# A change to a kernel

A Trainium2 kernel in raw Bass. Each change is traced through the code before it is run; then its result is given, and at the end why.

## The inputs

From the reference program:

~~~python
kernel_name = 'mk_xattn_seq_d4_seqx_r2_4af5ff'
~~~

The reference program's inputs, by name, type and shape:

~~~text
x: float32 [2, 2048, 512]
ctx_2048: float32 [2, 77, 1024]
mask_S_fk1: float32 [2048]
mask_S_fk0: float32 [2048]
L0_xattn_Wq: float32 [512, 1024]
L0_xattn_Wk: float32 [1024, 1024]
L0_xattn_Wv: float32 [1024, 1024]
L0_xattn_Wo: float32 [1024, 512]
L0_xattn_bo: float32 [512]
L0_xattn_token_indices_A: int32 [2]
L0_xattn_token_indices_B: int32 [2]
L1_xattn_wq: float32 [512, 512]
L1_xattn_wk: float32 [1024, 128]
L1_xattn_wv: float32 [1024, 128]
L1_xattn_wo: float32 [512, 512]
L1_xattn_norm_w: float32 [512]
L2_xattn_Wq: float32 [512, 1024]
L2_xattn_Wk: float32 [1024, 1024]
L2_xattn_Wv: float32 [1024, 1024]
L2_xattn_Wo: float32 [1024, 512]
L2_xattn_bo: float32 [512]
L2_xattn_token_indices_A: int32 [2]
L2_xattn_token_indices_B: int32 [2]
L3_xattn_wq: float32 [512, 512]
L3_xattn_wk: float32 [1024, 128]
L3_xattn_wv: float32 [1024, 128]
L3_xattn_wo: float32 [512, 512]
L3_xattn_norm_w: float32 [512]
~~~

## The kernel

This version passes the check below. Parts that the changes do not touch are left out, as marked.

~~~python
from contextlib import ExitStack
import numpy as np
import concourse.bass as bass
from concourse import mybir
ALU = mybir.AluOpType
ACT = mybir.ActivationFunctionType
X = mybir.AxisListType.X
F32 = mybir.dt.float32
F32R = mybir.dt.float32r
I32 = mybir.dt.int32
P = 128
ROUNDS = 2
BATCH, ROWS, C = 2, 2048, 512
TOK, CTX = 77, 1024
HEADS = 16
DENSE_D, GROUP_D, KV_HEADS = 64, 32, 4
INNER = HEADS * DENSE_D
KEYS = HEADS * TOK
TILES = ROWS // P
CT, XT = C // P, CTX // P
PAIRS = INNER // P
CHUNKS = -(-KEYS // P)
# ... lines 23 to 32 left out
GROUP_SCALE = float(np.float32(1.0) / np.sqrt(GROUP_D).astype(np.float32))
S_BANKS = [(0, 6), (6, 6), (12, 4)]
T_BANKS = [(0, 4), (4, 4), (8, 2)]
def rows_of(c):
    return min(P, KEYS - c * P)
def pairs_of(c):
    return range(c * P // (2 * TOK), (c * P + rows_of(c) - 1) // (2 * TOK) + 1)
# ... lines 40 to 48 stand in the diff
    with ctx:
        def sem(name):
            return ctx.enter_context(nc.semaphore(name))
        def sb(name, shape, dt=F32, scope=ctx):
            return scope.enter_context(nc.sbuf_tensor(name, shape, dt))
        ident = sb("ident", [P, P])
# ... lines 55 to 61 stand in the diff
        x_ring = sb("x_ring", [P, TILES, C])
        wst = [sb("wst0", [P, XT, C])]
        with ExitStack() as s:
            wst.append(sb("wst1", [P, XT, C], F32, s))
        with ExitStack() as s:
            qt_hi = sb("qt_hi", [P, 2, CT, 2 * P], F32R, s)
            qt_lo = sb("qt_lo", [P, 2, CT, 2 * P], F32R, s)
        sb("wst1_place", [P, XT, C])
        small = sb("small", [P, 88])
        banks = ctx.enter_context(nc.psum_tensor("banks", [P, 8, BANK], F32))
        with ExitStack() as s:
            kt_hi = sb("kt_hi", [P, CT, KEYS], F32R, s)
            kt_lo = sb("kt_lo", [P, CT, KEYS], F32R, s)
            vt_hi = sb("vt_hi", [P, CHUNKS, C], F32R, s)
            vt_lo = sb("vt_lo", [P, CHUNKS, C], F32R, s)
        with ExitStack() as s:
            gq_hi = sb("gq_hi", [P, CT, C], F32R, s)
            gq_lo = sb("gq_lo", [P, CT, C], F32R, s)
            go_hi = sb("go_hi", [P, CT, C], F32R, s)
            go_lo = sb("go_lo", [P, CT, C], F32R, s)
# ... lines 82 to 101 stand in the diff
            pt_hi = sb("pt_hi", [P, CHUNKS, P], F32R, s)
            pt_lo = sb("pt_lo", [P, CHUNKS, P], F32R, s)
# ... lines 104 to 117 stand in the diff
            gpt_hi = sb("gpt_hi", [P, CHUNKS, 2 * P], F32R, s)
            gpt_lo = sb("gpt_lo", [P, CHUNKS, 2 * P], F32R, s)
            xn = sb("xn", [P, 2, C], F32, s)
        with ExitStack() as s:
# ... lines 122 to 128 stand in the diff
        g_sum = [small[:, 16:32], small[:, 0:16]]
        g_rcp_of = [small[:, 32:48], small[:, 56:72]]
        g_row_max = small[:, 72:88]
        ssq = small[:, 48:50]
# ... lines 133 to 135 left out
        x_mid = nc.dram_tensor("x_mid", [BATCH, TILES, P, C], F32, kind="Internal").ap()
        const_in = sem("const_in")
        passed = sem("passed")
        stage_done = sem("stage_done")
        x_there = sem("x_there")
        x_in = [sem(f"x_in{i}") for i in range(TILES)]
        x_out = [sem(f"x_out{i}") for i in range(TILES)]
        xs_ready = sem("xs_ready")
        x_updated = sem("x_updated")
        w_in = [sem("w_in0"), sem("w_in1")]
# ... lines 146 to 153 stand in the diff
        d_shifted, d_exp, d_sum, d_rcp = sem("d_shifted"), sem("d_exp"), sem("d_sum"), sem("d_rcp")
        d_probs, d_bo_added = sem("d_probs"), sem("d_bo_added")
        d_pt_raw, d_pt_hi, d_pt_lo = sem("d_pt_raw"), sem("d_pt_hi"), sem("d_pt_lo")
        d_out = sem("d_out")
        consts_raw = sem("consts_raw")
        g_proj, kv_hi, kv_lo = sem("g_proj"), sem("kv_hi"), sem("kv_lo")
        k_spread, k_built = sem("k_spread"), sem("k_built")
        v_spread, v_built = sem("v_spread"), sem("v_built")
        wq_hi, wq_lo, wo_hi, wo_lo = sem("wq_hi"), sem("wq_lo"), sem("wo_hi"), sem("wo_lo")
        exponent_set = sem("exponent_set")
        g_sq, g_var, g_rms, g_xn = sem("g_sq"), sem("g_var"), sem("g_rms"), sem("g_xn")
        g_xt_raw, g_xt_hi, g_xt_lo = sem("g_xt_raw"), sem("g_xt_hi"), sem("g_xt_lo")
        g_q, g_qt_hi, g_qt_lo = sem("g_q"), sem("g_qt_hi"), sem("g_qt_lo")
        g_scores, g_max, g_shifted, g_exp = sem("g_scores"), sem("g_max"), sem("g_shifted"), sem("g_exp")
        g_sum_done, g_rcp, g_probs = sem("g_sum_done"), sem("g_rcp"), sem("g_probs")
# ... lines 169 to 175 stand in the diff
            eng.sem_inc(passed, 1)
        def sweep(eng, first, last, loops, step):
            i = first
            for lo, hi in loops:
# ... lines 180 to 189 left out
        def there(i, d, lo=0, n=TILES):
            return not isinstance(i, int) or lo <= i + d < n
        def duo(m, d):
            return there(m, d, 0, ALL_DUOS)
        def product(pe, dst, pairs, first=True, last=True, check=True):
            n = 3 * len(pairs)
            at = 0
            for (a_hi, a_lo), (b_hi, b_lo) in pairs:
                for a, b in ((a_hi, b_hi), (a_hi, b_lo), (a_lo, b_hi)):
                    mm = pe.matmul(dst, a, b, start=first and at == 0, stop=last and at == n - 1,
# ... lines 200 to 232 stand in the diff
                    mm = pe.transpose(banks[:, 6, ct * P:(ct + 1) * P], xs[:, u % 2, ct * P:(ct + 1) * P], ident[:, :])
                mm.then_inc(d_xt_raw, 1)
# ... lines 235 to 240 stand in the diff
                            pe.wait_ge(d_pt_lo, 3 * g - 8 + k)
                        for c in range(c0, c0 + ncs):
# ... lines 243 to 250 stand in the diff
                        if there(i, -1):
                            pe.wait_ge(d_biased, 3 * g - 2 + k)
                        cols = slice(h0 * TOK, (h0 + nh) * TOK)
                        product(pe, banks[:, k, 0:nh * TOK],
                                [((xt_hi[:, u % 2, ct, :], xt_lo[:, u % 2, ct, :]), (kt_hi[:, ct, cols], kt_lo[:, ct, cols]))
                                 for ct in range(CT)]).then_inc(d_scores, 1)
# ... lines 257 to 263 stand in the diff
                            pe.wait_ge(d_pt_lo, 3 * g - 5 + c // 4)
                        r = rows_of(c)
# ... lines 266 to 282 stand in the diff
                for b in range(BATCH):
                    for kt in range(XT):
                        mm = pe.matmul(banks[0:TOK, 3 + b, 0:P], ctx_sb[:, kt, b * TOK:(b + 1) * TOK], wv[:, kt, :],
                                       start=kt == 0, stop=kt == XT - 1)
                    mm.then_inc(g_proj, 1)
# ... lines 288 to 293 left out
            def spread_v(b):
                pe.wait_ge(kv_lo, 3 * rnd + 3)
                if b == 0:
                    pe.wait_ge(k_built, KV_HEADS * rnd + 1)
                for n in range(V_LOADS):
                    bank, at = v_load(b, n)
                    if at >= V_BANKS:
# ... lines 301 to 307 stand in the diff
                d = d0 + m
                for k, (h0, nh) in enumerate(S_BANKS):
                    if side == 0 and duo(m, -1):
                        pe.wait_ge(g_shifted, 6 * d - 2 + k)
                    if side == 1:
                        pe.wait_ge(g_shifted, 6 * d + 1 + k)
                    for grp in range(h0 // 4, -(-(h0 + nh) // 4)):
                        lo, hi = max(h0, 4 * grp), min(h0 + nh, 4 * grp + 4)
                        cols = slice((lo - 4 * grp) * TOK, (hi - 4 * grp) * TOK)
                        own = slice(side * P, (side + 1) * P)
                        mm = product(pe, banks[:, k, (lo - h0) * TOK:(hi - h0) * TOK],
                                     [((qt_hi[:, u % 2, grp, own], qt_lo[:, u % 2, grp, own]),
                                       (gk[:, grp, 0, u // DUOS, cols], gk[:, grp, 1, u // DUOS, cols]))])
                    mm.then_inc(g_scores, 1)
            def turn_probs(t, side, before):
                pe.wait_ge(g_probs, t + 1)
                for k, (c0, ncs) in enumerate(T_BANKS):
                    if before:
                        pe.wait_ge(g_pt_lo, 3 * t - 2 + k)
                    for c in range(c0, c0 + ncs):
                        mm = pe.transpose(banks[0:rows_of(c), 3 + k, (c - c0) * P:(c - c0 + 1) * P],
                                          g_pr[:, side, c * P:c * P + rows_of(c)], ident[:, :])
                    mm.then_inc(g_pt_raw, 1)
            def step(m, u):
# ... lines 332 to 341 left out
                if duo(m, 1):
# ... lines 343 to 346 left out
                    for g in range(KV_HEADS):
                        if g % 2 == 0 and duo(m, -2):
                            pe.wait_ge(x_updated, a0 + 2 * m - 3 + g // 2)
                        mm = product(pe, banks[:, 6 + g // 2, g % 2 * 2 * P:(g % 2 + 1) * 2 * P],
# ... lines 351 to 358 left out
                if duo(m, -1):
                    pe.wait_ge(g_pt_lo, 6 * d)
                    for g in range(KV_HEADS):
# ... lines 362 to 366 left out
                        mm = product(pe, banks[:, 6 + g // 2, g % 2 * 2 * P:(g % 2 + 1) * 2 * P],
# ... lines 368 to 377 left out
                if duo(m, 2):
# ... lines 379 to 381 left out
                    for side in range(2):
                        for ct in range(CT):
                            mm = pe.transpose(banks[:, side, ct * P:(ct + 1) * P], xn[:, side, ct * P:(ct + 1) * P], ident[:, :])
                        mm.then_inc(g_xt_raw, 1)
                if duo(m, -1):
# ... lines 387 to 389 left out
                    for side in range(2):
                        own = slice(side * P, (side + 1) * P)
                        product(pe, banks[:, 6 + side, :], [((ot_hi[:, ct, own], ot_lo[:, ct, own]), (go_hi[:, ct, :], go_lo[:, ct, :]))
                                                            for ct in range(CT)]).then_inc(g_out, 1)
# ... lines 394 to 399 left out
        def of_round(w, rnd):
            return w[bass.ds(rnd, 1)].rearrange("r (t p) n -> p (r t) n", p=P)
        def dense_project_act(act, rnd):
            parts = [of_round(w, rnd)[:, :, q * C:(q + 1) * C] for w in (d_wk, d_wv) for q in range(2)]
            parts += [of_round(d_wq_t, rnd), of_round(d_wo, rnd)]
            act.dma_start(wst[0][:, :, :], parts[0]).then_inc(w_in[0], 16)
            act.dma_start(wst[1][:, :, :], parts[1]).then_inc(w_in[1], 16)
            for dst, src in ((tok_sb, token_c), (idx_i, d_idx[bass.ds(rnd, 1)].rearrange("r p n -> p (r n)")),
                             (m_sb[:, 0, :], mask_a), (m_sb[:, 1, :], mask_b),
                             (bo_sb, d_bo[bass.ds(rnd, 1)].rearrange("r p n -> p (r n)"))):
                act.dma_start(dst[:, :], src).then_inc(aux_in, 16)
            for n in range(4):
                for t in range(4 * n, 4 * n + 4):
                    act.wait_ge(proj_done, 16 * rnd + t + 1)
# ... lines 414 to 420 stand in the diff
                    act.wait_ge(d_scores, 3 * (g0 + i) - 3)
                act.activation(xt_hi[:, u % 2, :, :].rearrange("p t n -> p (t n)"), banks[:, 6, :],
                               ACT.Copy).then_inc(d_xt_hi, 1)
            def step(i, u):
                g = g0 + i
                if there(i, -2):
                    if there(i, -3):
                        act.wait_ge(d_out, g - 2)
# ... lines 429 to 441 stand in the diff
            full = ncs if rows_of(c0 + ncs - 1) == P else ncs - 1
            ins = act.activation(dst[:, c0:c0 + full, :], banks[:, bank, 0:full * P].rearrange("p (c n) -> p c n", n=P), ACT.Copy)
            if full < ncs:
                c, r = c0 + full, rows_of(c0 + full)
                ins = act.activation(dst[0:r, c, :], banks[0:r, bank, full * P:ncs * P], ACT.Copy)
            return ins
        def rest_of_probs(dve, k, bank, hi, lo):
            c0, ncs = T_BANKS[k]
            full = ncs if rows_of(c0 + ncs - 1) == P else ncs - 1
            at = slice(c0, c0 + full)
            ins = dve.tensor_tensor(lo[:, at, :], banks[:, bank, 0:full * P].rearrange("p (c n) -> p c n", n=P),
                                    hi[:, at, :].bitcast(F32), ALU.subtract)
            if full < ncs:
                c, r = c0 + full, rows_of(c0 + full)
                ins = dve.tensor_tensor(lo[0:r, c, :], banks[0:r, bank, full * P:ncs * P],
# ... lines 457 to 462 left out
        def group_act(act, rnd, x0):
# ... lines 464 to 471 left out
            def step(m, u):
# ... lines 473 to 504 left out
                if duo(m, 3):
                    act.wait_ge(g_rms, d + 4)
                    act.sem_inc(passed, 1)
                    for side in range(2):
                        ins = act.activation(xn[:, side, :], ring(m, u, 6 + side), ACT.Copy, scale=rms[:, side:side + 1])
# ... lines 510 to 515 left out
            act.activation(k1[:, 0, :], banks[:, 2, 0:BATCH * TOK], ACT.Copy).then_inc(kv_hi, 1)
            for b in range(BATCH):
                act.wait_ge(g_proj, 3 * rnd + b + 2)
                act.activation(v1[0:TOK, b, 0, :], banks[0:TOK, 3 + b, 0:P], ACT.Copy).then_inc(kv_hi, 1)
            step(-2, -2)
            act.activation(go_hi[:, :, :], wst[0][:, 4:8, :], ACT.Copy).then_inc(wo_hi, 1)
            sweep(act, -1, ALL_DUOS, DUO_LOOPS, step)
        BIAS_LINKS = 20
        def bias_dve(dve, rnd):
            links = 0
            def linked(ins):
                nonlocal links
                links += 1
                ins.then_inc(bias_link, 1)
                dve.wait_ge(bias_link, BIAS_LINKS * rnd + links)
            dve.wait_ge(aux_in, 80 * rnd + 80)
# ... lines 532 to 538 left out
            linked(dve.tensor_scalar(m_sb[:, :, :], m_sb[:, :, :], -1.0, 1.0, ALU.mult, ALU.add))
            def outer(dst, s, n):
                mask = m_sb[:, s, :].unsqueeze(2).broadcast_to([P, TILES, TOK])
                token = hot[:, n, :].unsqueeze(1).broadcast_to([P, TILES, TOK])
                return dve.tensor_tensor(dst[:, :, :], mask, token, ALU.mult)
            outer(bias8, 0, 0)
            linked(outer(bias_b, 1, 2))
# ... lines 546 to 580 stand in the diff
                                  xt_hi[:, u % 2, :, :].rearrange("p t n -> p (t n)").bitcast(F32), ALU.subtract).then_inc(d_xt_lo, 1)
            def step(i, u):
                g = g0 + i
                pr = probs[:, u % 2, :]
                if there(i, -3):
                    dve.wait_ge(d_out, g - 2)
                    dve.wait_ge(d_bo_added, g - 2)
                    dve.tensor_tensor(slot(i - 3), banks[:, 7, :], slot(i - 3), ALU.add).then_inc(x_updated, 1)
                if there(i, -2):
# ... lines 590 to 597 stand in the diff
                        dve.wait_ge(d_scores, 3 * g + k + 1)
                        dve.tensor_tensor(heads3(pr[:, h0 * TOK:(h0 + nh) * TOK], nh), heads3(banks[:, k, 0:nh * TOK], nh),
                                          bias.unsqueeze(1).broadcast_to([P, nh, TOK]), ALU.add).then_inc(d_biased, 1)
                if there(i, 1, 1):
                    xt_rest(i + 1, u + 1)
                if there(i, 0):
                    wide = heads3(pr, HEADS)
                    dve.wait_ge(d_biased, 3 * g + 3)
                    dve.tensor_reduce(row_max, wide, X, ALU.max).then_inc(d_max, 1)
                    dve.wait_ge(d_max, g + 1)
                    dve.tensor_tensor(wide, wide, row_max.unsqueeze(2).broadcast_to([P, HEADS, TOK]),
                                      ALU.subtract).then_inc(d_shifted, 1)
                    dve.wait_ge(d_exp, g + 1)
                    dve.tensor_reduce(row_sum, wide, X, ALU.add).then_inc(d_sum, 1)
                    dve.wait_ge(d_sum, g + 1)
                    dve.reciprocal(row_rcp, row_sum).then_inc(d_rcp, 1)
# ... lines 614 to 619 stand in the diff
            def build_v(b):
                for n in range(V_LOADS):
                    bank, at = v_load(b, n)
                    dve.wait_ge(v_spread, BATCH * V_LOADS * rnd + at + 1)
                    for c in (2 * n, 2 * n + 1):
                        r = rows_of(c)
                        rows = banks[0:r, bank, c % 2 * 2 * P:(c % 2 + 1) * 2 * P].rearrange("p (a n) -> p a n", a=2)
                        for g in range(KV_HEADS):
# ... lines 628 to 630 left out
                            ins = dve.tensor_tensor(gv[0:r, b, s0, :, :].rearrange("p a (r n) -> p a r n", r=4),
# ... lines 632 to 634 left out
                    ins.then_inc(v_built, 1)
            def shift(t, side):
                for k, (h0, nh) in enumerate(S_BANKS):
# ... lines 638 to 642 left out
                    dve.tensor_tensor(heads3(g_pr[:, side, h0 * TOK:(h0 + nh) * TOK], nh), scores,
                                      top.unsqueeze(2).broadcast_to([P, nh, TOK]), ALU.subtract).then_inc(g_shifted, 1)
# ... lines 645 to 655 left out
            def q_rest(d, u, half_of):
                dve.wait_ge(g_qt_hi, 2 * d + 3 + half_of)
                own = slice(2 * half_of, 2 * half_of + 2)
                dve.tensor_tensor(qt_lo[:, (u + 1) % 2, own, :], two_groups(banks[:, 6 + half_of, :], 2),
                                  qt_hi[:, (u + 1) % 2, own, :].bitcast(F32), ALU.subtract).then_inc(g_qt_lo, 1)
            def step(m, u):
# ... lines 662 to 676 left out
                if duo(m, -1):
                    for half_of in range(2):
                        own = slice(2 * half_of, 2 * half_of + 2)
# ... lines 680 to 690 left out
                if duo(m, -1):
                    for side in range(2):
                        dve.wait_ge(g_out, 2 * d - 1 + side)
                        own = ring(m, u, side - 2)
# ... lines 695 to 716 left out
        def group_pool(pool, rnd):
            d0 = rnd * ALL_DUOS
            def normalise(t, side):
                pool.wait_ge(g_rcp, t + 1)
                wide = heads3(g_pr[:, side, :], HEADS)
                pool.tensor_tensor(wide, wide, g_rcp_of[side].unsqueeze(2).broadcast_to([P, HEADS, TOK]),
                                   ALU.mult).then_inc(g_probs, 1)
            def step(m, u):
# ... lines 725 to 728 left out
                if duo(m, 3):
# ... lines 730 to 732 left out
                    pool.sem_inc(passed, 1)
                    pool.tensor_scalar(mean_sq, ssq, 1.0 / C, EPS, ALU.mult, ALU.add).then_inc(g_var, 1)
# ... lines 735 to 739 left out
            pool.sem_inc(passed, 1)
            pool.tensor_tensor(go_lo[:, :, :], wst[0][:, 4:8, :], go_hi[:, :, :].bitcast(F32), ALU.subtract).then_inc(wo_lo, 1)
# ... lines 742 to 744 left out
        def _(pe):
            pe.wait_ge(const_in, 16 * 5)
            with pe.Fori(0, ROUNDS) as rnd:
                for n in range(4):
                    pe.wait_ge(w_in[n % 2], 48 * rnd + 16 * (n // 2 + 1))
                    for m in range(4):
                        t = 4 * n + m
                        if t >= 8:
                            pe.wait_ge(proj_read, 16 * rnd + t - 7)
                        for kt in range(XT):
# ... lines 755 to 768 stand in the diff
            act.activation(select[:, :], select_raw[:, :], ACT.Copy)
# ... lines 770 to 831 stand in the diff
            for dst, src in ((ident[:, :], ident_c), (half[:, :], half_c), (quarter[:, :], quarter_c), (member[:, :, :], member_c)):
                sp.dma_start(dst, src).then_inc(const_in, 16)
            sp.dma_start(select_raw[:, :], select_c).then_inc(consts_raw, 16)
            sp.dma_start(spread_raw[:, :], spread_c).then_inc(consts_raw, 16)
            x_t = x.rearrange("b (t p) n -> b t p n", p=P)
            out_t = out.rearrange("b (t p) n -> b t p n", p=P)
            sp.wait_ge(w_in[0], 48)
            for i in range(TILES):
                sp.dma_start(x_ring[:, i, :], x_t[0, i]).then_inc(x_in[i], 16)
            def announce(i, s):
                sp.wait_ge(x_in[i], 16 * s + 16)
                sp.sem_inc(x_there, 1)
            for i in range(TILES - AHEAD):
                announce(i, 0)
            def stage(s, dst, src, src_ready=None):
                def load(i):
                    sp.wait_ge(x_out[i], 16 * s + 16)
                    sp.dma_start(x_ring[:, i, :], src[i]).then_inc(x_in[i], 16)
                for i in range(TILES):
                    sp.wait_ge(x_updated, TILES * s + i + 1)
                    sp.dma_start(dst[i], x_ring[:, i, :]).then_inc(x_out[i], 16)
# ... lines 853 to 862 left out
            with sp.Fori(1, ROUNDS * 2 - 1) as t:
                stage(2 * t, x_mid[0], x_mid[1])
                stage(2 * t + 1, x_mid[1], x_mid[0])
            stage(ROUNDS * 4 - 2, out_t[0], x_mid[1])
            stage(ROUNDS * 4 - 1, out_t[1], None)
            for i in range(TILES):
# ... lines 869 to 875 stand in the diff
            member[:, FIRST_SLOT[g] + n] = (c * P + rows[:, None]) // TOK == 4 * g + np.arange(4)
    return {
        "ident_c": np.eye(P, dtype=np.float32),
# ... lines 879 to 885 stand in the diff
    }
def kernel(**inputs):
    import concourse.bacc as bacc
    from concourse.bass_utils import run_bass_kernel_spmd as run
    a = {k: np.asarray(v) for k, v in inputs.items()}
    def both(name):
        return np.stack([a[f"L{n}_xattn_{name}"] for n in (0, 2)])
# ... lines 893 to 921 left out
~~~

## The check

Each version is built for the chip and then run in the instruction-level simulator with its race detector on. The run must end, and the outputs must be finite and agree with the reference within bounds. A version can fail by a data race, a semaphore race, a deadlock, NaN or inf, wrong values, a read of memory that it has not written, or a refusal by the build. The simulator fills memory that was never written with NaN and refuses most reads of bytes that still belong to an earlier tile.

## Change 1, to the kernel above

~~~diff
--- before.py
+++ after.py
@@ -40,9 +40,11 @@
 GROUP_CHUNKS = [range(g * 4 * TOK // P, ((g + 1) * 4 * TOK - 1) // P + 1) for g in range(KV_HEADS)]
 FIRST_SLOT = [sum(len(x) for x in GROUP_CHUNKS[:g]) for g in range(KV_HEADS + 1)]
 SLOTS = FIRST_SLOT[KV_HEADS]
-WINDOW = 3 * P
 def window_start(p):
     return p * 2 * TOK // P * P
+WINDOW_AT = [0]
+for _p in range(PAIRS):
+    WINDOW_AT.append(WINDOW_AT[-1] + (-(-(_p + 1) * 2 * TOK // P)) * P - window_start(_p))
 def build(nc, x, ctx_t, mask_a, mask_b, d_wq_t, d_wk, d_wv, d_wo, d_bo, d_idx,
           g_wq, g_wk, g_wv, g_wo, g_norm, ident_c, half_c, quarter_c, member_c, select_c, spread_c, token_c, out):
     ctx = ExitStack()
@@ -55,7 +57,7 @@
         half = sb("half", [P, 2])
         quarter = sb("quarter", [P, 4])
         member = sb("member", [P, SLOTS, 4])
-        select = sb("select", [TOK, KEYS], F32R)
+        select = sb("select", [TOK, TOK + P], F32R)
         spread = sb("spread", [P, KV_HEADS * P], F32R)
         norm_sb = sb("norm_sb", [P, CT])
         ctx_sb = sb("ctx_sb", [P, XT, BATCH * TOK])
@@ -82,20 +84,27 @@
             gk = sb("gk", [P, KV_HEADS, 2, BATCH, 4 * TOK], F32R, s)
             gv = sb("gv", [P, BATCH, SLOTS, 2, P], F32R, s)
         with ExitStack() as s:
-            select_raw = sb("select_raw", [TOK, KEYS], F32, s)
+            select_raw = sb("select_raw", [TOK, TOK + P], F32, s)
             spread_raw = sb("spread_raw", [P, KV_HEADS * P], F32, s)
+            tok_sb = sb("tok_sb", [P, TOK], F32, s)
+            idx_i = sb("idx_i", [P, 4], I32, s)
+            idx_f = sb("idx_f", [P, 8], F32, s)
+            hot = sb("hot", [P, 8, TOK], F32, s)
+            bias_b = sb("bias_b", [P, TILES, TOK], F32, s)
+            m_sb = sb("m_sb", [P, 2, TILES], F32, s)
         sb("tables_place", [P, 2 * CT * KEYS + 2 * CHUNKS * C])
         with ExitStack() as s:
             bias8 = sb("bias8", [P, TILES, TOK], F32, s)
             bo_sb = sb("bo_sb", [P, C], F32, s)
             k_t = sb("k_t", [P, PAIRS, BATCH * TOK], F32, s)
             v_t = sb("v_t", [P, PAIRS, BATCH * TOK], F32, s)
+            k_bd = sb("k_bd", [P, PAIRS, 2 * TOK], F32, s)
         with ExitStack() as s:
             ot_hi = sb("ot_hi", [P, CT, 2 * P], F32R, s)
             ot_lo = sb("ot_lo", [P, CT, 2 * P], F32R, s)
             g_pr = sb("g_pr", [P, 2, KEYS], F32, s)
             squares = sb("squares", [P, 2, C], mybir.dt.bfloat16, s)
-        sb("layer_place", [P, 2 * CT * 2 * P + 2 * KEYS + C + 16])
+        sb("layer_place", [P, TILES * TOK + C + 2 * PAIRS * BATCH * TOK + PAIRS * 2 * TOK])
         with ExitStack() as s:
             xt_hi = sb("xt_hi", [P, 2, CT, P], F32R, s)
             xt_lo = sb("xt_lo", [P, 2, CT, P], F32R, s)
@@ -104,14 +113,8 @@
             probs = sb("probs", [P, 2, KEYS], F32, s)
             xs = sb("xs", [P, 2, C], F32, s)
         with ExitStack() as s:
-            k_bd = sb("k_bd", [P, PAIRS, 2 * TOK], F32, s)
-            v_bd = sb("v_bd", [P, PAIRS, WINDOW], F32, s)
-            tok_sb = sb("tok_sb", [P, TOK], F32, s)
-            idx_i = sb("idx_i", [P, 4], I32, s)
-            idx_f = sb("idx_f", [P, 8], F32, s)
-            hot = sb("hot", [P, 8, TOK], F32, s)
-            bias_b = sb("bias_b", [P, TILES, TOK], F32, s)
-            m_sb = sb("m_sb", [P, 2, TILES], F32, s)
+            sb("before_probs", [P, 2 * 2 * CT * P + 2 * CHUNKS * P], F32, s)
+            v_bd = sb("v_bd", [P, WINDOW_AT[PAIRS]], F32, s)
         with ExitStack() as s:
             gxt_hi = sb("gxt_hi", [P, CT, 2 * P], F32R, s)
             gxt_lo = sb("gxt_lo", [P, CT, 2 * P], F32R, s)
@@ -122,7 +125,7 @@
             sb("gxt_place", [P, 2 * CT * 2 * P], F32, s)
             k1 = sb("k1", [P, 2, BATCH * TOK], F32R, s)
             v1 = sb("v1", [P, BATCH, 2, P], F32R, s)
-        sb("work_place", [P, 2 * CT * 2 * P + 2 * CHUNKS * 2 * P + 2 * C + 16])
+        sb("work_place", [P, 2 * CT * 2 * P + 2 * CHUNKS * 2 * P + 2 * C])
         row_max = small[:, 0:16]
         row_sum = small[:, 16:32]
         row_rcp = small[:, 32:48]
@@ -146,8 +149,9 @@
         gw_in = sem("gw_in")
         aux_in = sem("aux_in")
         proj_done, proj_read = sem("proj_done"), sem("proj_read")
-        bd_ready, zero_done = sem("bd_ready"), sem("zero_done")
-        tab_done, tab_hi, tab_lo = sem("tab_done"), sem("tab_hi"), sem("tab_lo")
+        kbd_ready, vbd_ready, zero_done = sem("kbd_ready"), sem("vbd_ready"), sem("zero_done")
+        kt_raw, kt_hi_made, kt_lo_made = sem("kt_raw"), sem("kt_hi_made"), sem("kt_lo_made")
+        vt_raw, vt_hi_made, vt_lo_made = sem("vt_raw"), sem("vt_hi_made"), sem("vt_lo_made")
         bias_link = sem("bias_link")
         d_xt_raw, d_xt_hi, d_xt_lo = sem("d_xt_raw"), sem("d_xt_hi"), sem("d_xt_lo")
         d_scores, d_biased, d_max = sem("d_scores"), sem("d_biased"), sem("d_max")
@@ -169,7 +173,7 @@
         g_pt_raw, g_pt_hi, g_pt_lo = sem("g_pt_raw"), sem("g_pt_hi"), sem("g_pt_lo")
         g_o, g_ot_hi, g_ot_lo = sem("g_o"), sem("g_ot_hi"), sem("g_ot_lo")
         g_out = sem("g_out")
-        STAGES = 6
+        STAGES = 2
         def stage_end(eng, rnd, n):
             eng.drain().then_inc(stage_done, 1)
             eng.wait_ge(stage_done, 4 * STAGES * rnd + 4 * (n + 1))
@@ -200,33 +204,33 @@
                                    skip_group_check=not check)
                     at += 1
             return mm
-        GROUPS = CT * len(S_BANKS) + CHUNKS
-        def dense_tables_pe(pe, rnd, b):
-            base = (rnd * BATCH + b) * GROUPS
-            pe.wait_ge(w_in[0], 48 * rnd + 48)
-            pe.wait_ge(bd_ready, (rnd * BATCH + b) * 9 + 1)
-            n = 0
-            for ct in range(CT):
-                for k, (h0, nh) in enumerate(S_BANKS):
-                    if n >= 8:
-                        pe.wait_ge(tab_lo, base + n - 7)
-                    for p in range(h0 // 2, (h0 + nh) // 2):
-                        at = (p - h0 // 2) * 2 * TOK
-                        mm = pe.matmul(banks[:, n % 8, at:at + 2 * TOK], wst[0][:, p, ct * P:(ct + 1) * P],
-                                       k_bd[:, p, :], start=True, stop=True)
-                    mm.then_inc(tab_done, 1)
-                    n += 1
-            pe.wait_ge(w_in[1], 48 * rnd + 48)
-            pe.wait_ge(bd_ready, (rnd * BATCH + b) * 9 + 9)
+        GROUPS = [(ct, h0, nh) for ct in range(CT) for h0, nh in S_BANKS]
+        KT_BANKS = (0, 1, 2, 6)
+        VT_BANKS = (3, 4, 5)
+        HALF = len(GROUPS) // 2
+        def key_table_pe(pe, visit, numbers):
+            for n in numbers:
+                ct, h0, nh = GROUPS[n]
+                if n >= len(KT_BANKS):
+                    pe.wait_ge(kt_lo_made, visit * len(GROUPS) + n - len(KT_BANKS) + 1)
+                for p in range(h0 // 2, (h0 + nh) // 2):
+                    at = (p - h0 // 2) * 2 * TOK
+                    mm = pe.matmul(banks[:, KT_BANKS[n % 4], at:at + 2 * TOK], wst[0][:, p, ct * P:(ct + 1) * P],
+                                   k_bd[:, p, :], start=True, stop=True)
+                mm.then_inc(kt_raw, 1)
+        def value_table_pe(pe, visit):
+            pe.wait_ge(vbd_ready, visit + 1)
             for c in range(CHUNKS):
-                pe.wait_ge(tab_lo, base + n - 7)
+                if c >= len(VT_BANKS):
+                    pe.wait_ge(vt_lo_made, visit * CHUNKS + c - len(VT_BANKS) + 1)
                 for p in pairs_of(c):
-                    at = c * P - window_start(p)
-                    mm = pe.matmul(banks[0:rows_of(c), n % 8, :], v_bd[:, p, at:at + rows_of(c)], wst[1][:, p, :],
+                    at = WINDOW_AT[p] + c * P - window_start(p)
+                    mm = pe.matmul(banks[0:rows_of(c), VT_BANKS[c % 3], :], v_bd[:, at:at + rows_of(c)], wst[1][:, p, :],
                                    start=p == pairs_of(c)[0], stop=p == pairs_of(c)[-1])
-                mm.then_inc(tab_done, 1)
-                n += 1
-        def dense_tiles_pe(pe, g0, a0):
+                mm.then_inc(vt_raw, 1)
+        def dense_pe(pe, rnd, b):
+            visit = rnd * BATCH + b
+            g0, a0 = visit * TILES, (rnd * 2 * BATCH + b) * TILES
             def turn_x(i, u):
                 pe.wait_ge(xs_ready, g0 + i + 1)
                 for ct in range(CT):
@@ -235,6 +239,8 @@
             def step(i, u):
                 g = g0 + i
                 if there(i, -2):
+                    if isinstance(i, int) and i == 2:
+                        pe.wait_ge(vt_lo_made, CHUNKS * (visit + 1))
                     pe.wait_ge(d_probs, g - 1)
                     for k, (c0, ncs) in enumerate(T_BANKS):
                         if there(i, -3):
@@ -243,8 +249,12 @@
                             mm = pe.transpose(banks[0:rows_of(c), 3 + k, (c - c0) * P:(c - c0 + 1) * P],
                                               probs[:, u % 2, c * P:c * P + rows_of(c)], ident[:, :])
                         mm.then_inc(d_pt_raw, 1)
-                if isinstance(i, int) and i == 0:
-                    turn_x(0, 0)
+                if isinstance(i, int) and i == TILES and b < BATCH - 1:
+                    pe.wait_ge(kbd_ready, visit + 2)
+                    pe.wait_ge(d_biased, 3 * (g0 + TILES))
+                    key_table_pe(pe, visit + 1, range(HALF))
+                if isinstance(i, int) and i == TILES + 1 and b < BATCH - 1:
+                    key_table_pe(pe, visit + 1, range(HALF, len(GROUPS)))
                 if there(i, 0):
                     pe.wait_ge(d_xt_lo, g + 1)
                     for k, (h0, nh) in enumerate(S_BANKS):
@@ -257,7 +267,7 @@
                 if there(i, 1, 1):
                     turn_x(i + 1, u + 1)
                 if there(i, -2):
-                    if there(i, -3):
+                    if there(i, -3) or b:
                         pe.wait_ge(x_updated, a0 + i - 2)
                     for c in range(CHUNKS):
                         if c % 4 == 0:
@@ -266,17 +276,28 @@
                         mm = product(pe, banks[:, 7, :], [((pt_hi[0:r, c, :], pt_lo[0:r, c, :]), (vt_hi[0:r, c, :], vt_lo[0:r, c, :]))],
                                      first=c == 0, last=c == CHUNKS - 1)
                     mm.then_inc(d_out, 1)
+            if b == 0:
+                pe.wait_ge(w_in[0], 48 * rnd + 48)
+                pe.wait_ge(kbd_ready, visit + 1)
+                pe.wait_ge(proj_read, 16 * rnd + 16)
+                key_table_pe(pe, visit, range(len(GROUPS)))
+            pe.wait_ge(kt_lo_made, len(GROUPS) * (visit + 1))
+            turn_x(0, 0)
+            if b == 0:
+                pe.wait_ge(w_in[1], 48 * rnd + 48)
+            value_table_pe(pe, visit)
             sweep(pe, 0, TILES + 1, [TILE_LOOP], step)
         V_BANKS = 3
         V_LOADS = CHUNKS // 2
         def v_load(b, n):
             return 3 + (b * V_LOADS + n) % V_BANKS, b * V_LOADS + n
+        def kv_weights(n):
+            return wst[0][:, 2 * n:2 * n + 2, :].rearrange("p a n -> p (a n)").rearrange("p (t n) -> p t n", t=XT)
         def group_pe(pe, rnd, a0):
             d0 = rnd * ALL_DUOS
             def project():
                 pe.wait_ge(gw_in, 80 * rnd + 80)
-                wk = wst[0][:, 0:2, :].rearrange("p a n -> p (a n)").rearrange("p (t n) -> p t n", t=XT)
-                wv = wst[0][:, 2:4, :].rearrange("p a n -> p (a n)").rearrange("p (t n) -> p t n", t=XT)
+                wk, wv = kv_weights(0), kv_weights(1)
                 for kt in range(XT):
                     mm = pe.matmul(banks[:, 2, 0:BATCH * TOK], wk[:, kt, :], ctx_sb[:, kt, :], start=kt == 0, stop=kt == XT - 1)
                 mm.then_inc(g_proj, 1)
@@ -301,7 +322,7 @@
                         pe.wait_ge(v_built, BATCH * V_LOADS * rnd + at - V_BANKS + 1)
                     for c in (2 * n, 2 * n + 1):
                         r = rows_of(c)
-                        mm = pe.matmul(banks[0:r, bank, c % 2 * 2 * P:(c % 2 + 1) * 2 * P], select[:, c * P:c * P + r],
+                        mm = pe.matmul(banks[0:r, bank, c % 2 * 2 * P:(c % 2 + 1) * 2 * P], select[:, c * P % TOK:c * P % TOK + r],
                                        v1[0:TOK, b, :, :].rearrange("p a n -> p (a n)"), start=True, stop=True)
                     mm.then_inc(v_spread, 1)
             def scores(m, u, side):
@@ -414,7 +435,15 @@
                     act.activation((k_t if t < PAIRS else v_t)[:, t % PAIRS, :], banks[:, t % 8, 0:BATCH * TOK],
                                    ACT.Copy).then_inc(proj_read, 1)
                 act.dma_start(wst[n % 2][:, :, :], parts[n + 2]).then_inc(w_in[n % 2], 16)
-        def dense_tiles_act(act, g0):
+        def key_table_act(act, visit, numbers):
+            for n in numbers:
+                ct, h0, nh = GROUPS[n]
+                act.wait_ge(kt_raw, visit * len(GROUPS) + n + 1)
+                act.activation(kt_hi[:, ct, h0 * TOK:(h0 + nh) * TOK], banks[:, KT_BANKS[n % 4], 0:nh * TOK],
+                               ACT.Copy).then_inc(kt_hi_made, 1)
+        def dense_act(act, rnd, b):
+            visit = rnd * BATCH + b
+            g0 = visit * TILES
             def xt_part(i, u):
                 act.wait_ge(d_xt_raw, g0 + i + 1)
                 if there(i, -2):
@@ -429,13 +458,22 @@
                     for k, (c0, ncs) in enumerate(T_BANKS):
                         act.wait_ge(d_pt_raw, 3 * g - 5 + k)
                         copy_probs(act, k, 3 + k, pt_hi[:, :, :]).then_inc(d_pt_hi, 1)
-                if isinstance(i, int) and i == 0:
-                    xt_part(0, 0)
+                if isinstance(i, int) and i == TILES and b < BATCH - 1:
+                    key_table_act(act, visit + 1, range(HALF))
+                if isinstance(i, int) and i == TILES + 1 and b < BATCH - 1:
+                    key_table_act(act, visit + 1, range(HALF, len(GROUPS)))
                 if there(i, 1, 1):
                     xt_part(i + 1, u + 1)
                 if there(i, 0):
                     act.wait_ge(d_shifted, g + 1)
                     act.activation(probs[:, u % 2, :], probs[:, u % 2, :], ACT.Exp, scale=DENSE_SCALE).then_inc(d_exp, 1)
+            if b == 0:
+                key_table_act(act, visit, range(len(GROUPS)))
+            xt_part(0, 0)
+            for c in range(CHUNKS):
+                r = rows_of(c)
+                act.wait_ge(vt_raw, visit * CHUNKS + c + 1)
+                act.activation(vt_hi[0:r, c, :], banks[0:r, VT_BANKS[c % 3], :], ACT.Copy).then_inc(vt_hi_made, 1)
             sweep(act, 0, TILES + 1, [TILE_LOOP], step)
         def copy_probs(act, k, bank, dst):
             c0, ncs = T_BANKS[k]
@@ -546,35 +584,33 @@
             linked(dve.tensor_tensor(bias8[:, :, :], bias8[:, :, :], bias_b[:, :, :], ALU.add))
             assert links == BIAS_LINKS
             dve.tensor_scalar(bias8[:, :, :], bias8[:, :, :], -SUPPRESS / DENSE_SCALE, None, ALU.mult)
-        def dense_tables_dve(dve, rnd, b):
-            mask = half[:, :].unsqueeze(2).broadcast_to([P, 2, TOK])
-            own = bass.ds(b * TOK, TOK)
+        def block_diagonal_k(dve, rnd, b):
             dve.tensor_tensor(k_bd[:, :, :].rearrange("p q (h k) -> p q h k", k=TOK),
-                              k_t[:, :, own].unsqueeze(2).broadcast_to([P, PAIRS, 2, TOK]),
+                              k_t[:, :, b * TOK:(b + 1) * TOK].unsqueeze(2).broadcast_to([P, PAIRS, 2, TOK]),
                               half[:, :].unsqueeze(1).unsqueeze(3).broadcast_to([P, PAIRS, 2, TOK]),
-                              ALU.mult).then_inc(bd_ready, 1)
+                              ALU.mult).then_inc(kbd_ready, 1)
+        def block_diagonal_v(dve, rnd, b):
             dve.wait_ge(zero_done, rnd * BATCH + b + 1)
             for p in range(PAIRS):
-                at = 2 * TOK * p - window_start(p)
-                dve.tensor_tensor(v_bd[:, p, at:at + 2 * TOK].rearrange("p (h k) -> p h k", k=TOK),
-                                  v_t[:, p, own].unsqueeze(1).broadcast_to([P, 2, TOK]), mask, ALU.mult).then_inc(bd_ready, 1)
-            base = (rnd * BATCH + b) * GROUPS
-            for n in range(CT * len(S_BANKS)):
-                ct, (h0, nh) = n // len(S_BANKS), S_BANKS[n % len(S_BANKS)]
+                at = WINDOW_AT[p] + 2 * TOK * p - window_start(p)
+                ins = dve.tensor_tensor(v_bd[:, at:at + 2 * TOK].rearrange("p (h k) -> p h k", k=TOK),
+                                        v_t[:, p, b * TOK:(b + 1) * TOK].unsqueeze(1).broadcast_to([P, 2, TOK]),
+                                        half[:, :].unsqueeze(2).broadcast_to([P, 2, TOK]), ALU.mult)
+            ins.then_inc(vbd_ready, 1)
+        def key_table_dve(dve, visit, numbers):
+            for n in numbers:
+                ct, h0, nh = GROUPS[n]
                 cols = slice(h0 * TOK, (h0 + nh) * TOK)
-                dve.wait_ge(tab_hi, base + n + 1)
-                dve.tensor_tensor(kt_lo[:, ct, cols], banks[:, n % 8, 0:nh * TOK], kt_hi[:, ct, cols].bitcast(F32),
-                                  ALU.subtract).then_inc(tab_lo, 1)
-            for c in range(CHUNKS):
-                n, r = CT * len(S_BANKS) + c, rows_of(c)
-                dve.wait_ge(tab_hi, base + n + 1)
-                dve.tensor_tensor(vt_lo[0:r, c, :], banks[0:r, n % 8, :], vt_hi[0:r, c, :].bitcast(F32),
-                                  ALU.subtract).then_inc(tab_lo, 1)
+                dve.wait_ge(kt_hi_made, visit * len(GROUPS) + n + 1)
+                dve.tensor_tensor(kt_lo[:, ct, cols], banks[:, KT_BANKS[n % 4], 0:nh * TOK], kt_hi[:, ct, cols].bitcast(F32),
+                                  ALU.subtract).then_inc(kt_lo_made, 1)
         def slot(i):
             return x_ring[:, i, :] if isinstance(i, int) else x_ring[:, bass.ds(i, 1), :].rearrange("p a n -> p (a n)")
         def heads3(ap, nh):
             return ap.rearrange("p (h k) -> p h k", h=nh)
-        def dense_tiles_dve(dve, g0, a0):
+        def dense_dve(dve, rnd, b):
+            visit = rnd * BATCH + b
+            g0, a0 = visit * TILES, (rnd * 2 * BATCH + b) * TILES
             def xt_rest(i, u):
                 dve.wait_ge(d_xt_hi, g0 + i + 1)
                 dve.tensor_tensor(xt_lo[:, u % 2, :, :].rearrange("p t n -> p (t n)"), banks[:, 6, :],
@@ -590,8 +626,11 @@
                     for k in range(3):
                         dve.wait_ge(d_pt_hi, 3 * g - 5 + k)
                         rest_of_probs(dve, k, 3 + k, pt_hi[:, :, :], pt_lo[:, :, :]).then_inc(d_pt_lo, 1)
-                if isinstance(i, int) and i == 0:
-                    xt_rest(0, 0)
+                if isinstance(i, int) and i == TILES and b < BATCH - 1:
+                    key_table_dve(dve, visit + 1, range(HALF))
+                if isinstance(i, int) and i == TILES + 1 and b < BATCH - 1:
+                    block_diagonal_v(dve, rnd, b + 1)
+                    key_table_dve(dve, visit + 1, range(HALF, len(GROUPS)))
                 if there(i, 0):
                     bias = bias8[:, i, :] if isinstance(i, int) else bias8[:, bass.ds(i, 1), :].rearrange("p a n -> p (a n)")
                     for k, (h0, nh) in enumerate(S_BANKS):
@@ -614,6 +653,20 @@
                     dve.wait_ge(d_rcp, g + 1)
                     dve.tensor_tensor(wide, wide, row_rcp.unsqueeze(2).broadcast_to([P, HEADS, TOK]),
                                       ALU.mult).then_inc(d_probs, 1)
+                if isinstance(i, int) and i == TILES - 2 and b < BATCH - 1:
+                    block_diagonal_k(dve, rnd, b + 1)
+            if b == 0:
+                dve.wait_ge(proj_read, 16 * rnd + PAIRS)
+                block_diagonal_k(dve, rnd, b)
+                dve.wait_ge(proj_read, 16 * rnd + 2 * PAIRS)
+                block_diagonal_v(dve, rnd, b)
+                key_table_dve(dve, visit, range(len(GROUPS)))
+            xt_rest(0, 0)
+            for c in range(CHUNKS):
+                r = rows_of(c)
+                dve.wait_ge(vt_hi_made, visit * CHUNKS + c + 1)
+                dve.tensor_tensor(vt_lo[0:r, c, :], banks[0:r, VT_BANKS[c % 3], :], vt_hi[0:r, c, :].bitcast(F32),
+                                  ALU.subtract).then_inc(vt_lo_made, 1)
             sweep(dve, 0, TILES + 2, [TILE_LOOP], step)
         def group_dve(dve, rnd):
             d0 = rnd * ALL_DUOS
@@ -755,14 +808,11 @@
                             mm = pe.matmul(banks[:, t % 8, 0:BATCH * TOK], wst[n % 2][:, kt, m * P:(m + 1) * P],
                                            ctx_sb[:, kt, :], start=kt == 0, stop=kt == XT - 1)
                         mm.then_inc(proj_done, 1)
+                for b in range(BATCH):
+                    dense_pe(pe, rnd, b)
                 stage_end(pe, rnd, 0)
-                with pe.Fori(0, BATCH) as b:
-                    dense_tables_pe(pe, rnd, b)
-                    stage_end(pe, rnd, 2 * b + 1)
-                    dense_tiles_pe(pe, (rnd * BATCH + b) * TILES, (rnd * 2 * BATCH + b) * TILES)
-                    stage_end(pe, rnd, 2 * b + 2)
                 group_pe(pe, rnd, (rnd * 2 * BATCH + BATCH) * TILES)
-                stage_end(pe, rnd, 5)
+                stage_end(pe, rnd, 1)
         @block.scalar
         def _(act):
             act.wait_ge(consts_raw, 16 * 2)
@@ -770,62 +820,52 @@
             act.activation(spread[:, :], spread_raw[:, :], ACT.Copy)
             with act.Fori(0, ROUNDS) as rnd:
                 dense_project_act(act, rnd)
+                for b in range(BATCH):
+                    dense_act(act, rnd, b)
                 stage_end(act, rnd, 0)
-                with act.Fori(0, BATCH) as b:
-                    base = (rnd * BATCH + b) * GROUPS
-                    for n in range(CT * len(S_BANKS)):
-                        ct, (h0, nh) = n // len(S_BANKS), S_BANKS[n % len(S_BANKS)]
-                        act.wait_ge(tab_done, base + n + 1)
-                        act.activation(kt_hi[:, ct, h0 * TOK:(h0 + nh) * TOK], banks[:, n % 8, 0:nh * TOK],
-                                       ACT.Copy).then_inc(tab_hi, 1)
-                    for c in range(CHUNKS):
-                        n, r = CT * len(S_BANKS) + c, rows_of(c)
-                        act.wait_ge(tab_done, base + n + 1)
-                        act.activation(vt_hi[0:r, c, :], banks[0:r, n % 8, :], ACT.Copy).then_inc(tab_hi, 1)
-                    stage_end(act, rnd, 2 * b + 1)
-                    dense_tiles_act(act, (rnd * BATCH + b) * TILES)
-                    stage_end(act, rnd, 2 * b + 2)
                 group_act(act, rnd, (rnd * 2 * BATCH + BATCH) * TILES)
-                stage_end(act, rnd, 5)
+                stage_end(act, rnd, 1)
         @block.vector
         def _(dve):
             dve.wait_ge(const_in, 16 * 5)
             with dve.Fori(0, ROUNDS) as rnd:
                 bias_dve(dve, rnd)
+                for b in range(BATCH):
+                    dense_dve(dve, rnd, b)
                 stage_end(dve, rnd, 0)
-                with dve.Fori(0, BATCH) as b:
-                    dense_tables_dve(dve, rnd, b)
-                    stage_end(dve, rnd, 2 * b + 1)
-                    dense_tiles_dve(dve, (rnd * BATCH + b) * TILES, (rnd * 2 * BATCH + b) * TILES)
-                    stage_end(dve, rnd, 2 * b + 2)
                 group_dve(dve, rnd)
-                stage_end(dve, rnd, 5)
+                stage_end(dve, rnd, 1)
         @block.gpsimd
         def _(pool):
             pool.memset(exponent, -0.5).then_inc(exponent_set, 1)
             pool.wait_ge(exponent_set, 1)
             with pool.Fori(0, ROUNDS) as rnd:
-                stage_end(pool, rnd, 0)
                 for b in range(BATCH):
-                    pool.memset(v_bd[:, :, :], 0.0).then_inc(zero_done, 1)
-                    stage_end(pool, rnd, 2 * b + 1)
-                    if b == BATCH - 1:
-                        for dst, src in ((wst[0][:, 0:2, :].rearrange("p a n -> p (a n)").rearrange("p (t n) -> p t n", t=XT), of_round(g_wk, rnd)),
-                                         (wst[0][:, 2:4, :].rearrange("p a n -> p (a n)").rearrange("p (t n) -> p t n", t=XT), of_round(g_wv, rnd)),
-                                         (wst[0][:, 4:8, :], of_round(g_wo, rnd)), (wst[1][:, 0:4, :], of_round(g_wq, rnd)),
-                                         (norm_sb[:, :], g_norm[bass.ds(rnd, 1)].rearrange("r p n -> p (r n)"))):
-                            pool.dma_start(dst, src).then_inc(gw_in, 16)
                     stage, g = rnd * 2 * BATCH + b, (rnd * BATCH + b) * TILES
+                    if b == 0:
+                        pool.memset(v_bd[:, :], 0.0).then_inc(zero_done, 1)
+                        pool.wait_ge(aux_in, 80 * rnd + 80)
                     for i in range(TILES):
+                        if i == 2 and b > 0:
+                            pool.wait_ge(d_pt_raw, 3 * g)
+                            pool.sem_inc(passed, 1)
+                            pool.memset(v_bd[:, :], 0.0).then_inc(zero_done, 1)
                         pool.wait_ge(x_in[i], 16 * stage + 16)
-                        if i >= 2:
+                        if i >= 2 or b > 0:
                             pool.wait_ge(d_xt_raw, g + i - 1)
                         pool.sem_inc(passed, 1)
                         pool.tensor_copy(xs[:, i % 2, :], x_ring[:, i, :]).then_inc(xs_ready, 1)
                         pool.tensor_tensor(x_ring[:, i, :], x_ring[:, i, :], bo_sb[:, :], ALU.add).then_inc(d_bo_added, 1)
-                    stage_end(pool, rnd, 2 * b + 2)
+                        if i == 3 and b == BATCH - 1:
+                            pool.wait_ge(vt_raw, BATCH * CHUNKS * (rnd + 1))
+                            pool.sem_inc(passed, 1)
+                            for dst, src in ((kv_weights(0), of_round(g_wk, rnd)), (kv_weights(1), of_round(g_wv, rnd)),
+                                             (wst[0][:, 4:8, :], of_round(g_wo, rnd)), (wst[1][:, 0:4, :], of_round(g_wq, rnd)),
+                                             (norm_sb[:, :], g_norm[bass.ds(rnd, 1)].rearrange("r p n -> p (r n)"))):
+                                pool.dma_start(dst, src).then_inc(gw_in, 16)
+                stage_end(pool, rnd, 0)
                 group_pool(pool, rnd)
-                stage_end(pool, rnd, 5)
+                stage_end(pool, rnd, 1)
         @block.sync
         def _(sp):
             sp.dma_start(ctx_sb[:, :, :], ctx_t.rearrange("(t p) n -> p t n", p=P)).then_inc(const_in, 16)
@@ -869,7 +909,6 @@
                 sp.wait_ge(x_out[i], 16 * ROUNDS * 4)
 def constants():
     rows = np.arange(P)
-    keys = np.arange(KEYS)
     member = np.zeros((P, SLOTS, 4), np.float32)
     for g, chunks in enumerate(GROUP_CHUNKS):
         for n, c in enumerate(chunks):
@@ -879,7 +918,7 @@
         "half_c": (rows[:, None] // DENSE_D == np.arange(2)).astype(np.float32),
         "quarter_c": (rows[:, None] // GROUP_D == np.arange(4)).astype(np.float32),
         "member_c": member,
-        "select_c": (keys[None, :] % TOK == np.arange(TOK)[:, None]).astype(np.float32),
+        "select_c": (np.arange(TOK + P)[None, :] % TOK == np.arange(TOK)[:, None]).astype(np.float32),
         "spread_c": np.concatenate([(rows[:, None] == g * GROUP_D + rows[None, :] % GROUP_D).astype(np.float32)
                                     for g in range(KV_HEADS)], axis=1),
         "token_c": np.ascontiguousarray(np.broadcast_to(np.arange(TOK, dtype=np.float32), (P, TOK))),
~~~

### Trace

1. The diff, hunk by hunk.
- Constants: `WINDOW` is replaced by the prefix table `WINDOW_AT`.
- `select` and `select_raw` shrink from KEYS=1232 to TOK+P=205 columns. `tok_sb`, `idx_i`, `idx_f`, `hot`, `bias_b`, `m_sb` move over the tables region. `k_bd` moves to the layer region. `v_bd` is packed and starts where `probs` starts.
- Semaphores: `kbd_ready`, `vbd_ready`, `kt_*`, `vt_*` replace `bd_ready` and `tab_*`. STAGES goes from 6 to 2.
- PE, ACT, DVE: key tables use banks 0,1,2,6 and value tables banks 3,4,5. Batch 1's key table is built in steps 16 and 17 of batch 0. The inner stage ends go.
- `spread_v` indexes `select` by `c * P % TOK`.
- Pool: memset at the start of batch 0 and at tile 2 of batch 1; group weight DMAs at tile 3 of batch 1.
- Constants: a smaller `select_c`.

2. Windows. Sizes for p=0..7: 256, 256, 256, 256, 384, 256, 256, 256, total 2176. p=4 runs from 512 to ceil(770/128)*128=896. The last read is p=7, c=9: 1152-1024=128, plus 80 rows, inside 256. For c=4 the pairs are 3 and 4, and p=3's window 384..640 holds 512..640. All reads are in bounds, and the memset covers all 2176.

3. Overlays, in fp32 words. `before_probs` is 2048+2560=4608, which is the offset of `probs` (xt 2*1024, pt 2*1280). `v_bd` ends at 6784; `xs` starts at 4608+2464=7072. So pool's `xs` copies never touch `v_bd`. Work contents: 8096 dense and 2048+5120+1024=8192 group, place 8192. Layer: 1232+512+1232+1232+1232=5440, equal to its place and above the group's 2048+2464+512=5024. The moved aux tensors end near word 2686 of the tables, inside `kt_hi` (4928). Space falls overall: select gives back 4108 bytes, the layer takes 1600.

4. Does ACT overwrite `bias_b`, `hot` or `m_sb` in `kt_hi` too early? `key_table_act` waits `kt_raw`, PE's key matmuls wait `kbd_ready`, and DVE raises that after `bias_dve`, whose `bias_b` consumer is linked and waited for. `select_raw` is read by ACT itself before its `proj_read` increments, which DVE waits for before it raises `kbd_ready`, so the same chain orders that read before ACT's own later write. Round 1's aux DMAs come after `stage_end(…, 1)` of all four engines. Closed.

5. The last `bias8` multiply by `-SUPPRESS / DENSE_SCALE` carries no increment, and the drain that followed it is gone. DVE reads `bias8` in step 0. The Trainium skill warns that a same-engine read after write is unsafe without a semaphore. Here a later DVE instruction raises `kbd_ready`, PE answers by `kt_raw`, ACT by `kt_hi_made`, and DVE waits on that. ScalarE and VectorE queues are stated to be strict FIFO, and other DVE work lies between. The round trip closes it.

6. Visit 0. PE waits `proj_read` 16*rnd+16, so all eight banks are free. n=4 waits `kt_lo_made` >= 1 (bank 0 read), n=11 waits 8. `block_diagonal_k` waits for 8 `proj_read` and v for 16, matching k_t first and v_t second. `turn_x(0, 0)` waits 12 `kt_lo_made`, so bank 6 is free. Value c=3 waits `vt_lo_made` >= 1, c=9 waits 7. ACT takes the key table, tile 0, then values; DVE and PE have the same order. No cycle.

7. Does `probs` overwrite `v_bd` while PE reads it? DVE step 0 writes `probs` after all ten `vt_hi_made`, each behind `vt_raw`. Banks 3..5 are reused in step 2 behind `vt_lo_made` CHUNKS*(visit+1).

8. Step 16 of batch 0. PE waits `kbd_ready` visit+2, which is the second increment. It waits `d_biased` 3*(g0+16), freeing banks 0..2. Bank 6's last occupant is tile 15, and step 15 waited `d_xt_lo`. `kt` was last read by step 15's scores, ahead of `kt_raw` in PE order, and matmuls complete in program order as the Trainium skill states under TensorE. n=4 and 5 wait for lo 1 and 2; ACT and DVE reach their halves after tile 14's probs copies, whose raw increments PE has already issued. No cycle.

9. The increment comes from `i == TILES - 2` with i an int. If `TILE_LOOP` covered 14 it would never be emitted and PE would hang at step 16. `TILE_LOOP` is left out. The printed conditions (`there` true for a loop variable) only bound it to 3..14, so this remains a residual risk. `i == 2` is necessarily outside, since `there(i, -3)` is false there.

10. Step 17. PE transposes tile 15 first, giving `d_pt_raw` = 3*(g0+16). Pool, at batch 1 tile 2, waits exactly 3*g, then zeroes `v_bd`; both probs slots have been read. Pool's tiles 0 and 1 need `d_xt_raw` g-1 and g, both met by step 14, and `x_in` of stage 1, whose loads follow early tiles' stores. DVE finishes tile 15's lo parts, waits `zero_done`, fills `v_bd`, then takes keys 6..11. PE's n=10 waits for lo 7, which DVE can supply. The product then waits `d_pt_lo` for c=0,4,8, so banks 3..5 are free for visit 1's values. Closed.

11. Visit 1. `turn_x(0, 0)` needs `xs_ready` g0+1, produced before pool's tile-2 wait. The xs slots are guarded by `if i >= 2 or b > 0`: tile 0 waits for count g-1, tile 14 turned. Slots of xt and pt are rewritten only after PE increments that follow their last reads. `vt_hi` is rewritten after `vt_raw`, behind tile 15's product. Bank 7 is guarded by `there(i, -3) or b`: at i=2 it waits `x_updated` a0, all of the previous stage. Step-0 score banks are covered by the full `kt_lo_made`.

12. `k_bd` is rewritten in step 14; PE read it in visit 0, and DVE waited `kt_hi_made`, which follows `kt_raw`. Closed.

13. Group weights. Pool at tile 3 waits `vt_raw` 20*(rnd+1), which is after every wst read in both visits. `d_xt_raw` g+2 comes from PE step 0, with no dependence on pool's later work. `kv_weights(0)` and `(1)` equal the old views.

14. `select`: the largest start is 76, plus 128 is 204, within 205. Column off+j matches (c*P+j)%77. Starts can now be odd fp32r elements; the Trainium skill asks only for element alignment, here 4 bytes.

15. Stage counts: four engines, twice a round, wait 8*rnd+4*(n+1). This matches the two calls per engine. `bo_sb` is read by pool behind `aux_in` 80*rnd+80.

16. Weighing: no fault was found on the printed lines. The riskiest access is pool's memset of `v_bd` over `probs`, closed by `pool.wait_ge(d_pt_raw, 3 * g)`. The residual doubts are the unseen `TILE_LOOP` bound and the odd fp32r start. The forecast is that the version passes.

Verdict before the run: it passes the check (chance of passing: 82 in 100).

### Result

The version passed the check.

## Why change 1 passed

A near version read memory that it had not written, or went out of bounds:

~~~text
RuntimeError: Attempt to read data for sbuf tensor bo_sb (id: 41) accessed memory that's potentially conflicting with
  - ot_lo (line 55, 
~~~

From that version to this one:

~~~diff
--- before.py
+++ after.py
@@ -845,4 +845,5 @@
                     if b == 0:
                         pool.memset(v_bd[:, :], 0.0).then_inc(zero_done, 1)
+                        pool.wait_ge(aux_in, 80 * rnd + 80)
                     for i in range(TILES):
                         if i == 2 and b > 0:
~~~

The easiest place to break was the GpSimd read of `bo_sb` in the first batch of a round. Removing `stage_end(pool, rnd, 0)` from the top of the GpSimd round removed its cover: VectorE reached that barrier only after `dve.wait_ge(aux_in, 80 * rnd + 80)` in `bias_dve`. The changed code replaces it with `pool.wait_ge(aux_in, 80 * rnd + 80)`. Five DMAs of 16 raise `aux_in` by 80 a round, and the load of `bo_sb` is one of them, so the full count of the round is reached only when `bo_sb` has landed too.

The near version lacks only that wait. Its message names a read of `bo_sb` conflicting with `ot_lo`. In words, `bo_sb` spans 1232 to 1744 of the layer region and `ot_lo` spans 1024 to 2048, so it lies wholly inside. The group layer writes `ot_lo`, so the failing read is likely in the second round, where a tile of `x_ring` can be ready before ACT has reloaded `bo_sb`. In the first round the x loads start only after `sp.wait_ge(w_in[0], 48)`, issued behind the aux DMAs, which delays GpSimd.

The rule comes from the code and the message: a reader of overlaid bytes must wait for the DMA that refills them, or be covered through another engine's wait on it.

The trace in hindsight. The forecast was right. Step 15 decided it: "`bo_sb` is read by pool behind `aux_in` 80*rnd+80". It gave this one clause, without linking it to the removed barrier or to the overlay with `ot_lo`; step 16 ranked the `v_bd` memset as riskiest instead, whose wait `3 * g` also recounts correctly. Recounted: windows 2176, work 8096 and 8192, layer 5440 and 5024, aux 2686, `select` end 204 of 205.

The pass settles step 9's doubt over the left-out `TILE_LOOP`: `kbd_ready` is raised. It settles step 14's odd float32r starts for the build and the simulator only; on a chip they are not run.

To carry over. When a change removes a barrier shared by several engines, list for each engine the reads that it covered only through another engine's wait. For overlaid buffers refilled by DMA each round, check that each such reader now waits on that DMA's full count, or is still covered through another engine's wait on it, in later rounds too.
